# A change to a kernel

A Trainium2 kernel in raw Bass. Each change is traced through the code before it is run; then its result is given, and at the end why.

## The inputs

From the reference program:

~~~python
kernel_name = 'mk_cond_seq_d4_seqx_r4_7df1fe'
~~~

The reference program's inputs, by name, type and shape:

~~~text
x: float32 [4, 512, 512]
itok_B_17_1546: int32 [4]
itok_B_1_2: int32 [4]
_lenS: int32 [4]
L0_cond_Wq: float32 [512, 512]
L0_cond_Wk: float32 [512, 512]
L0_cond_Wv: float32 [512, 512]
L0_cond_Wp: float32 [512, 512]
L0_cond_bp: float32 [512]
L0_cond_cW1: float32 [512, 2048]
L0_cond_cb1: float32 [2048]
L0_cond_cW2: float32 [2048, 512]
L0_cond_cb2: float32 [512]
L0_cond_mW1: float32 [1024, 2048]
L0_cond_mb1: float32 [2048]
L0_cond_mW2: float32 [2048, 512]
L0_cond_mb2: float32 [512]
L1_cond_W_down: float32 [3, 512, 256]
L1_cond_b_down: float32 [3, 256]
L1_cond_W_up: float32 [3, 256, 512]
L1_cond_b_up: float32 [3, 512]
L1_cond_gamma: float32 [3, 512]
L1_cond_beta: float32 [3, 512]
L2_cond_Wq: float32 [512, 512]
L2_cond_Wk: float32 [512, 512]
L2_cond_Wv: float32 [512, 512]
L2_cond_Wp: float32 [512, 512]
L2_cond_bp: float32 [512]
L2_cond_cW1: float32 [512, 2048]
L2_cond_cb1: float32 [2048]
L2_cond_cW2: float32 [2048, 512]
L2_cond_cb2: float32 [512]
L2_cond_mW1: float32 [1024, 2048]
L2_cond_mb1: float32 [2048]
L2_cond_mW2: float32 [2048, 512]
L2_cond_mb2: float32 [512]
L3_cond_W_down: float32 [3, 512, 256]
L3_cond_b_down: float32 [3, 256]
L3_cond_W_up: float32 [3, 256, 512]
L3_cond_b_up: float32 [3, 512]
L3_cond_ln_w: float32 [3, 512]
L3_cond_ln_b: float32 [3, 512]
~~~

## The kernel

This version passes the check below. Parts that the changes do not touch are left out, as marked.

~~~python
from contextlib import ExitStack
import numpy as np
import concourse.bass as bass
from concourse import mybir
F32, F32R, I32 = mybir.dt.float32, mybir.dt.float32r, mybir.dt.int32
ACT, ALU, AX = mybir.ActivationFunctionType, mybir.AluOpType, mybir.AxisListType
P = 128
D = 512
T = 512
KT = D // P
HID = 2048
HC = 256
MC = HC // P
CH = HID // HC
BATCHES, GROUP, LAYERS, ROLES = 4, 2, 2, 3
ROUNDS = LAYERS * BATCHES // GROUP
# ... lines 17 to 25 left out
PAIR_PARTS = ((0, 2, 1), (6, 1, 1), (3, 2, 2), (2, 2, 2))
# ... lines 27 to 31 left out
FOLDS = 2 * LAYERS
# ... lines 33 to 113 left out
    before, total = [], 0
# ... lines 115 to 222 left out
EARLY = (3, 5)
BATCHES_READY, READY_IN = {}, {}
for prep_layer in range(LAYERS):
    prep_left = list(PIECES_READY)
    for prep_n in range(-len(EARLY) if prep_layer == 0 else 0, SLOTS):
        prep_size = EARLY[prep_n] if prep_n < 0 else 2 if prep_n < CH else 3
# ... lines 229 to 232 left out
    return sum(per_piece(kind) for before in range(layer + 1) for kind, _ in BATCHES_READY.get((before, n), ()))
PLAIN_RING = {"P": 4, "A0": 0, "A1": 4, "U0": 8, "U1": 14, "d0": 0, "d1": 4, "u0": 8, "u1": 14}
def build(nc, x_t, codes, roles, fold_w, cms_w, mod_w, ada_w, vecs, avecs, out):
    folded = nc.dram_tensor("folded", (FOLDS, 2, P, PIECE), F32, kind="Internal").ap()
    ready_w = nc.dram_tensor("ready_w", (LAYERS, len(PIECE_AT), STAGE_BLOCKS, P, BLK), F32, kind="Internal").ap()
    ready_pair = nc.dram_tensor("ready_pair", (LAYERS, PAIRS, STAGE_BLOCKS, P, 2 * BLK), F32, kind="Internal").ap()
    x_mid = nc.dram_tensor("x_mid", (2, P, GROUP, KT, T), F32, kind="Internal").ap()
    ctx = ExitStack()
    with ctx:
# ... lines 242 to 273 left out
        vec = place("vec", [P, LAYERS, NVEC])
        avec = place("avec", [P, LAYERS * BATCHES, NAVEC])
        cbias = place("cbias", [P, LAYERS * BATCHES, KT])
# ... lines 277 to 292 left out
        copied, summed_once, prepared = ({n: sem(f"{name}{n + len(EARLY)}") for n in range(-len(EARLY), SLOTS - 1)}
# ... lines 294 to 296 left out
        fold_out = [sem("fold_out0"), sem("fold_out1")]
# ... lines 298 to 346 left out
        def staged(key):
            if key[1] == "E":
                first, n, step = PAIR_PARTS[key[3]]
                return stage_pair[:, first:first + (n - 1) * step + 1:step, :]
# ... lines 351 to 367 left out
        def batch_in(r, n):
            layer = 0 if r == 0 else r // 2 + 1 if r % 2 else LAYERS
# ... lines 370 to 420 left out
        def pair_lo(blk, j):
            return ph_lo[:, PAIR_PH[blk] + j, :] if blk in PAIR_PH else vc[:, PAIR_VC[blk][1] + j, :]
        def pair_raw(blk, j):
            return {B11: raw, T1: raw, T3: raw}.get(blk, raw_odd)[:, {B11: 0, T1: 0, T3: 2, B21: 0, T4: 0, B22: 2, T2: 2}[blk] + j, :]
        PAIR_TILE = {B11: (0, 1), B21: (0, 1), B22: (2, 3)}
        def hsum_at(r, n, blk):
            return r * ROUND_HSUMS + PAIR_HSUMS + len(HID_SUMS) * (n - CH) + HID_SUMS.index(blk) + 1
        def gelu_at(r, n, tile):
            order = (0, 1, 2, 3) if n == 0 else (0, 2, 3, 1) if amid(n) or n == CH else (0, 3, 1, 2)
            return (r * SLOTS + n) * 4 + order.index(tile) + 1
        block = ctx.enter_context(nc.Block())
        @block.sync
        def _(sp):
            def load(key, src):
                at = STAGE_OF[key]
                sp.wait_ge(w_lo, STAGE_FREE[key])
                sp.dma_start(stage[at][:, 0:4, :].rearrange("p k n -> p (k n)"), src).then_inc(stage_in[at], 16)
            def load_ready(key):
                layer, at = key[0] // 2, STAGE_OF[key]
                to = stage_pair if key[1] == "E" else stage[at]
                n = READY_IN[layer, key[1:]]
                sp.wait_ge(w_lo, STAGE_FREE[key])
                sp.wait_ge(prepared[n], 16 * batch_count(layer, n, lambda kind: 2))
                sp.dma_start(to[:, :, :], ready_piece(layer, *key[1:]).rearrange("b p n -> p b n")).then_inc(stage_in[at], 16)
            def prepare(layer, slot):
                under = ((A11, 0, 0), (A12, 0, 1), (S4, 0, 1), (S1, 1, 0), (S3, 1, 0), (S2, 1, 1), (A22, 1, 1))
                for kind, n in BATCHES_READY[layer, slot]:
                    to = ready_piece(layer, kind, n)
                    if n < CH:
                        piece = cms_w[2 * (layer * CH + n) + (kind == "E"), :, :]
                    else:
                        piece = mod_w[3 * (layer * CH + n - CH) + "ACD".index(kind), :, :]
                    if kind == "D":
                        halves = piece.rearrange("p (k m n) -> p k m n", k=2, m=2)
                        for first, last, m in ((A11, A12, 0), (S1, S2, 1), (S3, A22, 1)):
                            first, last = DOWN_AT[first], DOWN_AT[last]
                            sp.dma_start(to[first:last + 1:last - first, :, :].rearrange("b p n -> p b n"),
                                         halves[:, :, m, :]).then_inc(copied[slot], 16)
                        sp.dma_start(to[DOWN_AT[S4], :, :], halves[:, 1, 0, :]).then_inc(copied[slot], 16)
                    elif kind == "E":
                        chunks = cms_w[2 * (layer * CH + n - 1) + 1, :, :], piece
                        for block, m, k in under:
                            sp.dma_start(to[DOWN_AT[block], :, :].rearrange("p (k n) -> p k n", k=2),
                                         chunks[k].rearrange("p (k m n) -> p k m n", k=2, m=2)[:, :, m, :]).then_inc(copied[slot], 16)
                    else:
                        halves = piece.rearrange("p (k m n) -> p k m n", k=4, m=2)
                        for block, m, k in under:
                            sp.dma_start(to[UP_AT[block], :, :].rearrange("p (k n) -> p k n", k=2),
                                         halves[:, 2 * k:2 * k + 2, m, :]).then_inc(copied[slot], 16)
            def load_attend(r):
                layer = r // 2
                for w, names in enumerate((("A0", "A1"), ("U0", "U1"))):
                    sp.wait_ge(fold_out[w], layer * 16 + 16)
                    for q, name in enumerate(names):
                        load((r, name), folded[2 * layer + w, q, :, :])
            def load_up(r, n, part="A"):
                load_ready((r, part, n))
            def load_down(r, n):
                layer = r // 2
                if n < CH:
                    load((r, "D", n), cms_w[2 * (layer * CH + n) + 1, :, :])
                elif seven(n):
                    load_ready((r, "D", n))
                else:
                    load((r, "D", n), mod_w[3 * (layer * CH + n - CH) + 2, :, :])
            def load_pair(r, n):
                load_ready((r, "E", n))
            def load_ada(r, b, q):
                role = sp.value_load(role_sb[0:1, (r % 2) * GROUP + b:(r % 2) * GROUP + b + 1], min_val=0, max_val=ROLES - 1)
                src = ada_w[bass.ds(((r // 2) * ROLES + role) * 2 + q, 1), :, :].rearrange("a p n -> (a p) n")
                load((r, "du"[q] + str(b)), src)
            def keep_x(r):
                to = x_mid[r] if r < 2 else out[r - 2]
                done = x_kept if r < 2 else out_done
                for n in range(GROUP * KT):
                    sp.wait_ge(x_final, r * GROUP * KT + n + 1)
                    sp.dma_start(to[:, n // KT, n % KT, :], xs[:, n // KT, n % KT, :]).then_inc(done, 16)
            for q in range(N_FOLD):
                if q >= 4:
                    sp.wait_ge(w_lo, q - 3)
# ... lines 501 to 513 stand in the diff
                        sp.wait_ge(x_kept, 16 * GROUP * KT * r)
                    else:
                        sp.wait_ge(out_done, 16 * GROUP * KT)
                    sp.dma_start(xs[:, :, :, :], x_t[1] if r == 1 else x_mid[r - 2]).then_inc(x_res, 16)
                for n in range(1, SLOTS):
                    if batch_in(r, n - 1) is not None:
                        prepare(batch_in(r, n - 1), n - 1)
                    if n + 1 < SLOTS:
                        load_up(r, n + 1)
                    else:
                        load_ada(r, 0, 0)
                        load_ada(r, 1, 0)
                    if n >= CH:
                        load_down(r, n)
                    if CH <= n + 1 < SLOTS:
                        load_up(r, n + 1, "C")
                    if n < CH and not paired(n):
                        load_down(r, n)
                    elif n % 2 == 0 and paired(n):
                        load_pair(r, n + 1)
                load_ada(r, 0, 1)
                load_ada(r, 1, 1)
                if r + 1 < ROUNDS:
                    sp.wait_ge(prod_done, prod_at(r, SLOTS - 1, Q3))
                    sp.dma_start(pc[:, :, :, :], x_t[1] if r == 0 else x_mid[r - 1]).then_inc(x_early, 16)
                    load_attend(r + 1)
            keep_x(ROUNDS - 1)
            sp.wait_ge(out_done, 16 * 2 * GROUP * KT)
        @block.gpsimd
        def _(pool):
            pool.memset(ident[:, :], 0.0).then_inc(iota_ready, 1)
            pool.memset(mean_f[:, :], 1.0 / D)
            pool.memset(eps[:, :], EPS)
            pool.iota(feat_i[:, :], pattern=[[P, KT]], base=0, channel_multiplier=1).then_inc(iota_ready, 1)
            pool.wait_ge(iota_ready, 1)
            pool.affine_select(out=ident[:, :], in_=ident[:, :], compare_op=ALU.not_equal, fill=1.0,
                               base=0, pattern=[[-1, P]], channel_multiplier=1).then_inc(const_ready, 1)
            pool.dma_start(role_sb[:, :], roles).then_inc(role_in, 16)
            pool.dma_start(vec[:, :, :], vecs).then_inc(small_in, 16)
            pool.dma_start(code_i[:, :], codes.to_broadcast((P, BATCHES))).then_inc(small_in, 16)
            pool.wait_ge(role_in, 16)
            for n in range(BATCHES):
                role = pool.value_load(role_sb[0:1, n:n + 1], min_val=0, max_val=ROLES - 1)
                for layer in range(LAYERS):
                    pool.dma_start(avec[:, BATCHES * layer + n, :],
                                  avecs[bass.ds(role + ROLES * layer, 1), :, :].rearrange("a p n -> (a p) n")).then_inc(avec_in, 16)
            def rows(w, block):
                return w[block, :, :].rearrange("(g q) n -> g (q n)", q=2048 // w.shape[2])
            def sum_once(layer, slot):
                pool.wait_ge(copied[slot], 16 * batch_count(layer, slot, COPIES.get))
                for kind, n in BATCHES_READY[layer, slot]:
                    w, at = ready_piece(layer, kind, n), UP_AT if kind in ("A", "C") else DOWN_AT
                    for block, more in ((S1, A22), (S3, A11), (S4, A22)):
                        pool.dma_start(rows(w, at[block]), rows(w, at[more]), accum_op=ALU.add, max_dma_last_dim=8192).then_inc(summed_once[slot], 16)
            def sum_twice(layer, slot):
                pool.wait_ge(summed_once[slot], 16 * batch_count(layer, slot, lambda kind: 3))
                for kind, n in BATCHES_READY[layer, slot]:
                    w, at = ready_piece(layer, kind, n), UP_AT if kind in ("A", "C") else DOWN_AT
                    for block in (S2, S4):
                        pool.dma_start(rows(w, at[block]), rows(w, at[S3]), accum_op=ALU.add, max_dma_last_dim=8192).then_inc(prepared[slot], 16)
            def sum_ahead(r, n):
                for step, before in ((sum_twice, 2), (sum_once, 1)):
                    if n >= before and batch_in(r, n - before) is not None:
                        step(batch_in(r, n - before), n - before)
            def hidden_sum(r, n, blk):
                if blk == T1:
                    pool.wait_ge(gelu_done, gelu_at(r, n, 2))
                    pool.wait_ge(h_lo, operand_at(r, n, B11))
                    pool.tensor_tensor(raw[:, 0, :], raw[:, 0, :], raw[:, 2, :], ALU.subtract).then_inc(hid_sum, 1)
                elif blk == T3:
                    pool.wait_ge(gelu_done, gelu_at(r, n, 3))
                    pool.wait_ge(hid_sum, hsum_at(r, n, T1))
                    pool.tensor_tensor(raw[:, 2, :], raw[:, 3, :], raw[:, 2, :], ALU.subtract).then_inc(hid_sum, 1)
                elif blk == T2:
                    pool.wait_ge(h_lo, operand_at(r, n, B22))
                    pool.wait_ge(hid_sum, hsum_at(r, n, T3))
                    pool.tensor_tensor(raw[:, 3, :], raw[:, 0, :], raw[:, 3, :], ALU.add).then_inc(hid_sum, 1)
                else:
                    pool.wait_ge(h_lo, operand_at(r, n, B21))
                    pool.wait_ge(hid_sum, hsum_at(r, n, T2))
                    pool.tensor_tensor(raw[:, 1, :], raw[:, 3, :], raw[:, 1, :], ALU.subtract).then_inc(hid_sum, 1)
            def pair_sum(r, i, blk, j):
                c = 2 * i
                if blk == T1:
                    pool.wait_ge(gelu_done, gelu_at(r, c, 2 + j))
                    pool.wait_ge(h_lo, pair_split_at(r, i, B11, j))
                    pool.tensor_tensor(raw[:, j, :], raw[:, j, :], raw[:, 2 + j, :], ALU.subtract).then_inc(hid_sum, 1)
                elif blk == T3:
                    pool.wait_ge(gelu_done, gelu_at(r, c + 1, 2 + j))
                    pool.wait_ge(hid_sum, pair_sum_at(r, i, T1, j))
                    pool.tensor_tensor(raw[:, 2 + j, :], raw_odd[:, 2 + j, :], raw[:, 2 + j, :], ALU.subtract).then_inc(hid_sum, 1)
                elif blk == T2:
                    pool.wait_ge(h_lo, pair_split_at(r, i, B22, j))
                    pool.wait_ge(hid_sum, pair_sum_at(r, i, T3, j))
                    pool.tensor_tensor(raw_odd[:, 2 + j, :], raw[:, j, :], raw_odd[:, 2 + j, :], ALU.add).then_inc(hid_sum, 1)
                else:
                    pool.wait_ge(h_lo, pair_split_at(r, i, B21, j))
                    pool.wait_ge(hid_sum, pair_sum_at(r, i, T2, j))
                    pool.tensor_tensor(raw_odd[:, j, :], raw_odd[:, 2 + j, :], raw_odd[:, j, :], ALU.subtract).then_inc(hid_sum, 1)
            def residual(r, b):
                if b == 0:
                    if r == 0:
                        pool.wait_ge(x_in, 16)
                    else:
                        pool.wait_ge(x_res, 16 * r)
                pool.wait_ge(added, added_at(r, CH - 1, b, KT - 1))
                pool.dma_start(xs[:, b, :, :], pc[:, b, :, :], accum_op=ALU.add).then_inc(res_added[b], 16)
            for step in (sum_once, sum_twice):
                for early in range(-len(EARLY), 0):
                    step(0, early)
            for r in range(ROUNDS):
                for n in range(1, CH):
                    i = n // 2
                    if n % 2 and paired(n):
                        pair_sum(r, i, T1, 0)
                        pair_sum(r, i, T1, 1)
                        sum_ahead(r, n)
                        for j in range(2):
                            pair_sum(r, i, T3, j)
                            pair_sum(r, i, T2, j)
                    elif n % 2 == 0:
                        pair_sum(r, i - 1, T4, 0)
                        pair_sum(r, i - 1, T4, 1)
                        sum_ahead(r, n)
                    else:
                        sum_ahead(r, n)
                residual(r, 0)
                for n in range(CH, SLOTS):
                    if n > CH:
                        hidden_sum(r, n - 1, T4)
                    else:
                        residual(r, 1)
                    sum_ahead(r, n)
                    if n < SLOTS - 1:
                        hidden_sum(r, n, T1)
                        hidden_sum(r, n, T3)
                        hidden_sum(r, n, T2)
        @block.tensor
        def _(pe):
            def tile(dst, parts, done_sem, ready=None, start=True):
                last = len(parts) - 1
                for n, (lh, ll, rh, rl) in enumerate(parts):
                    if ready:
                        ready(n)
                    pe.matmul(dst, lh, rh, start=start and n == 0, stop=False, skip_group_check=not start)
                    pe.matmul(dst, lh, rl, start=False, stop=False, skip_group_check=not start)
                    done = pe.matmul(dst, ll, rh, start=False, stop=n == last, skip_group_check=not start)
                if done_sem is not None:
                    done.then_inc(done_sem, 1)
            def plain_w(name, lo, hi):
                at = PLAIN_RING[name] * BLK
                return ring[:, 0, at + lo:at + hi], ring[:, 1, at + lo:at + hi]
            def fold(f):
                def operand(half, k):
                    hi, lo = fold_piece(f, 2 * half + k // 2)
                    return hi[:, k % 2, :], lo[:, k % 2, :]
                for m in range(KT):
                    if f >= 2:
                        pe.wait_ge(fold_raw, 4 * (f - 2) + m + 1)
                    parts = []
                    for k in range(KT):
                        lh, ll = operand(0, k)
                        parts.append((lh[:, m * P:(m + 1) * P], ll[:, m * P:(m + 1) * P], *operand(1, k)))
                    tile(bank[4 * (f % 2) + m][:, :], parts, fold_done,
                         (lambda k: pe.wait_ge(w_lo, 4 * f + 2 + k // 2 * 2)) if m == 0 else None)
            def project_y(b, m, dst):
                tile(dst, [(*plain_w(f"A{k // 2}", (k % 2) * D + m * P, (k % 2) * D + (m + 1) * P),
                            half_hi(xa, b, k), half_lo(xa, b, k)) for k in range(KT)], att_done)
            def project_v(b, m, dst):
                tile(dst, [(half_hi(xa, b, k)[:, m * P:(m + 1) * P], half_lo(xa, b, k)[:, m * P:(m + 1) * P],
                            *plain_w(f"U{k // 2}", (k % 2) * D, (k % 2 + 1) * D)) for k in range(KT)], att_done)
            def scores(b, m, dst):
                tile(dst, [(yp_hi(k)[:, m * P:(m + 1) * P], yp_lo(k)[:, m * P:(m + 1) * P],
                            half_hi(xa, b, k), half_lo(xa, b, k)) for k in range(KT)], att_done)
            def transposed(b, j, dst):
                for i in range(KT):
                    done = pe.transpose(dst[:, i * P:(i + 1) * P], pc[:, b, i, j * P:(j + 1) * P], ident[:, :])
                done.then_inc(att_done, 1)
            def attended(b, m, dst, p_hi, p_lo, ready=None):
                tile(dst, [(half_hi(vc, b, k)[:, m * P:(m + 1) * P], half_lo(vc, b, k)[:, m * P:(m + 1) * P],
                            p_hi(k), p_lo(k)) for k in range(KT)], att_done, ready)
            def stat(dst, b):
                pe.matmul(dst, mean_w[:, :], ls_hi(b), start=True, stop=False)
                pe.matmul(dst, mean_w[:, :], ls_lo(b), start=False, stop=True).then_inc(stat_done, 1)
            def norm_stat(r, what, banks):
                for b in range(GROUP):
                    pe.wait_ge(ls_lo_ready, r * 4 + (2 * what + b + 1))
                    stat(bank[banks[b]][:, :], b)
            V0_BANKS = (6, 7, 4, 5)
            def attend(r):
                before = r - 1
                s0, e0 = r * S_ATT, r * GROUP * KT
                pe.wait_ge(w_lo, W_AT[r, "A1"])
# ... lines 707 to 1011 left out
        def _(act):
# ... lines 1013 to 1363 left out
            def fold_copy(f):
                if f >= 2:
                    act.wait_ge(fold_out[f % 2], 16)
# ... lines 1367 to 1370 left out
                act.dma_start(folded[f].rearrange("q p n -> p q n"),
                              pc[:, f % 2, :, :].rearrange("p (q k) n -> p q (k n)", q=2)).then_inc(fold_out[f % 2], 16)
# ... lines 1373 to 1385 left out
            act.wait_ge(fold_out[0], 16 * LAYERS)
            act.wait_ge(fold_out[1], 16 * LAYERS)
            act.wait_ge(small_in, 32)
            act.wait_ge(avec_in, 16 * LAYERS * BATCHES)
# ... lines 1390 to 1418 left out
        def _(dve):
# ... lines 1420 to 1849 left out
            for layer in range(LAYERS):
# ... lines 1851 to 1853 left out
            dve.wait_ge(avec_in, 16 * LAYERS * BATCHES)
            dve.wait_ge(cbias_ready, LAYERS * BATCHES)
# ... lines 1856 to 1920 left out
~~~

## The check

Each version is built for the chip and then run in the instruction-level simulator with its race detector on. The run must end, and the outputs must be finite and agree with the reference within bounds. A version can fail by a data race, a semaphore race, a deadlock, NaN or inf, wrong values, a read of memory that it has not written, or a refusal by the build. The simulator fills memory that was never written with NaN and refuses most reads of bytes that still belong to an earlier tile.

## Change 1, to the kernel above

~~~diff
--- before.py
+++ after.py
@@ -501,13 +501,15 @@
                 sp.dma_start(fold_staging[:, q % 4, :], fold_w[q - q % 4 + FOLD_ORDER[q % 4]]).then_inc(fold_in[q % 4], 16)
             sp.wait_ge(role_in, 16)
             load_attend(0)
-            prepare(0, -2)
             for r in range(ROUNDS):
                 load((r, "P"), cms_w[2 * (r // 2) * CH, :, :])
                 if r == 0:
-                    prepare(0, -1)
+                    sp.wait_ge(fold_out[1], 16 * LAYERS)
+                    prepare(0, -2)
                 load_up(r, 1)
                 load_pair(r, 1)
+                if r == 0:
+                    prepare(0, -1)
                 if r:
                     keep_x(r - 1)
                     if r - 1 < 2:
~~~

### Trace

1. The diff has one hunk, in the `@block.sync` stream.
- `prepare(0, -2)` moves from before the round loop into round 0, after `load((r, "P"), ...)`.
- A new `sp.wait_ge(fold_out[1], 16 * LAYERS)` stands in front of it.
- `prepare(0, -1)` moves to after `load_up(r, 1)` and `load_pair(r, 1)`.
- Touched: `fold_out[1]`, `copied[-2]`, `copied[-1]`, and through them `summed_once`, `prepared`, `ready_w`, `ready_pair`, `stage_in`.

2. The new wait's value is 16 × 2 = 32. `fold_copy(f)` increments `fold_out[f % 2]` by 16, and FOLDS = 4, so `fold_out[1]` reaches 16 at f = 1 and 32 at f = 3. Could an early share of f = 3 mix with f = 1? The line `if f >= 2: act.wait_ge(fold_out[f % 2], 16)` holds the f = 3 DMA until f = 1 has landed in full. The value 32 is the final total and is met only one way. ACT also waits on that value in `act.wait_ge(fold_out[1], 16 * LAYERS)`.

3. Does fold 3 need anything that SP issues after the new wait? PE's `fold(3)` waits on `w_lo` up to 4·3 + 2 + 2 = 16 and on `fold_raw` for fold 1. The weights come from the `N_FOLD` staging loop, which SP finishes before `load_attend(0)`. ACT waits for both folds at 32 before the `small_in` and `avec_in` waits, so its fold copies belong to its prologue. The DVE and ACT prologue lines are left out. On the printed lines, fold 3 uses only the staging loads, so this wait is met.

4. The `prepared[-2]` chain runs as follows. `prepare(0, -2)` increments `copied[-2]`. Pool runs `for step in (sum_once, sum_twice): for early in range(-len(EARLY), 0): step(0, early)`, which unrolls to:
- `sum_once(0, -2)`
- `sum_once(0, -1)`
- `sum_twice(0, -2)`
- `sum_twice(0, -1)`

`prepared[slot]` is incremented only in `sum_twice`.

5. `sum_once(0, -1)` opens with `pool.wait_ge(copied[slot], 16 * batch_count(layer, slot, COPIES.get))`. Slot -1 has `prep_size = EARLY[-1]` = 5 pieces, and every kind issues copies in `prepare` (4 DMAs for D, 7 otherwise), so the target is above zero. The Trainium skill, page "DMA: Bandwidth & Descriptors", states that a semaphore wait happens on the issuing sequencer before dispatch. Pool therefore issues nothing past that wait, `sum_twice(0, -2)` included, until `copied[-1]` is full. Both `prepared[-2]` and `prepared[-1]` thus depend on `prepare(0, -1)`.

6. SP's new order in round 0 is `load P`, the `fold_out[1]` wait, `prepare(0, -2)`, `load_up(0, 1)`, `load_pair(0, 1)`, `prepare(0, -1)`. `load_up(0, 1)` calls `load_ready((0, "A", 1))`, which sets `n = READY_IN[layer, key[1:]]` and runs `sp.wait_ge(prepared[n], 16 * batch_count(layer, n, lambda kind: 2))`. The target is 32 for each piece of batch n in layer 0, and batch n holds at least the piece being loaded.

7. Which n applies? The lines that fill `READY_IN` are left out, so every value is tried.
- n = -2: needs `sum_twice(0, -2)`, which stands behind the `copied[-1]` wait.
- n = -1: needs `sum_twice(0, -1)`, behind the same wait.
- n ≥ 0: needs a `sum_ahead` in Pool's round loop, which comes after all four early steps. `batch_in(0, n)` gives layer 0, and SP's `prepare` for it stands in the slot loop further on.

No value lets the wait pass.

8. The cycle is closed. SP stops at `prepared[n]` in `load_up(0, 1)` with the semaphore at 0. Pool stops at `copied[-1]`, also at 0, because only `prepare(0, -1)` increments it and SP reaches that call after `load_up` and `load_pair`. In the old order both `prepare` calls came before `load_up(r, 1)`, which fed Pool's second wait.

9. Does anything fail before the stall? `prepare(0, -2)` reads `cms_w`, which is an input, and writes `ready_w` and `ready_pair`. Pool's accumulating DMAs on those blocks follow the `copied[-2]` wait. The move only delays the copies, so those accesses stay ordered. No operand, buffer or shape is new, which gives the build nothing to refuse. Rounds 1 to 3 skip both `if r == 0` branches and are never reached.

10. Weighing the findings: the new `fold_out[1]` wait closes on the ACT wait in `fold_copy` and on the staging loop. The moved `prepare(0, -1)` forms a cycle between SP and Pool that holds on every schedule and for every value of `READY_IN`. PE, ACT and DVE would then stall when they need the staged weights. The forecast is a deadlock in round 0 at `load_up(0, 1)`.

Verdict before the run: it deadlocks (chance of passing: 3 in 100).

### Result

The version deadlocked.

~~~text
DeadlockException: Deadlock detected!
simulate(): machine quiescent with 60 timeline(s) still parked — deadlock:
  core 0 I-13775: parked on SemWait { wait: SyncWait { sync_type: semaphore, id: 100, ant_name: Some("stage_in0"), wait_mode: sem_ge_imm, wait_value: Some(48), wait_reg: None }, receive_overhead_ns: 8 }
  core 0 I-1493: parked on SemWait { wait: SyncWait { sync_type: semaphore, id: 106, ant_name: Some("copied1"), wait_mode: sem_ge_imm, wait_value: Some(560), wait_reg: None }, receive_overhead_ns: 8 }
  core 0 I-150: parked on SemWait { wait: SyncWait { sync_type: semaphore, id: 139, ant_name: Some("prepared0"), wait_mode: sem_ge_imm, wait_value: Some(96), wait_reg: None }, receive_overhead_ns: 0 }
[cut]
~~~

## Trying a fix

Steps 5 to 8 found it: `prepared0` at 96 (slot -2, 3 pieces × 2 × 16) parks SP in `load_up(r, 1)`; `copied1` at 560 (slot -1, 35 copies × 16) parks Pool. The late `prepare(0, -1)` must precede `load_up`; this also covers `load_pair` whatever its batch.

~~~diff
--- before.py
+++ after.py
@@ -507,8 +507,7 @@
                     sp.wait_ge(fold_out[1], 16 * LAYERS)
                     prepare(0, -2)
+                    prepare(0, -1)
                 load_up(r, 1)
                 load_pair(r, 1)
-                if r == 0:
-                    prepare(0, -1)
                 if r:
                     keep_x(r - 1)
~~~

SP now issues the copies of both early slots before its first wait on `prepared`, so Pool's wait for 560 can pass and its sums follow. Their order is that of the passing kernel. The new `fold_out[1]` wait stays and has already passed in the failing run, since SP reached the wait on `prepared0`. No count or buffer changes; the remaining risk is an ordering fault later in the kernel that the deadlock hid, which seems small. Chance of passing: 96 in 100.

The patched version passed the check.

The run confirms that the cycle is gone; the version was not run on a chip. The patch cures the fault. It keeps the `fold_out[1]` wait but gives up the move of `prepare(0, -1)` behind the loads. The cause's "must precede" is too strong: Pool's `for step in (sum_once, sum_twice)` could finish slot -2 first. "Whatever its batch" holds only for early batches: for n ≥ 0 the first `prepare` comes after `load_pair(r, 1)`.

## Why change 1 failed

The deciding rule: a sequencer issues nothing past an unmet wait, so every later increment in its stream depends on that wait. The Trainium skill, "DMA: Bandwidth & Descriptors", places semaphore waits on the issuing sequencer. Before the change both early `prepare` calls preceded `load_up(r, 1)`. A chip would hang as well (not run): the Trainium skill, "Debugging Trainium Hangs", lists unsatisfiable semaphore waits as a cause.

The trace in hindsight. Steps 4 to 8 decided it: unrolling Pool's early loop put `sum_twice(0, -2)` behind the `copied[-1]` wait.

Step 7 lacked the `READY_IN` lines and tried every n; the message settles n = -2 for `load_up(0, 1)`. The batch of `load_pair(0, 1)` stays unprinted, and the patched version needs only that it is an early one.

Step 3 rested on left-out ACT and DVE prologue lines. The failing run had already passed the `fold_out[1]` wait when SP stopped, and the patched version keeps that wait. Step 2 took fold 3's call of `fold_copy` from unprinted lines.

To carry over. When a producer call is moved behind a wait on one engine, unroll the stream of the engine that increments the awaited semaphore. Check that no wait ahead of that increment needs the moved call.
